# A change to a kernel

A Trainium2 kernel in raw Bass. Each change is traced through the code before it is run; then its result is given, and at the end why.

## The inputs

From the reference program:

~~~python
kernel_name = 'mk_conv_seq_d2_conv_nchw512_6e242d'
~~~

The reference program's inputs, by name, type and shape:

~~~text
x: float32 [2, 512, 48, 48]
L0_conv_gn_w: float32 [512]
L0_conv_gn_b: float32 [512]
L0_conv_qkv_w: float32 [1536, 512]
L0_conv_qkv_b: float32 [1536]
L0_conv_proj_w: float32 [512, 512]
L0_conv_proj_b: float32 [512]
L1_conv_Wq: float32 [576, 512]
L1_conv_Wk: float32 [576, 512]
L1_conv_Wv: float32 [512, 512]
L1_conv_Wout: float32 [512, 512]
L1_conv_bout: float32 [512]
~~~

## The kernel

This version passes the check below. Parts that the changes do not touch are left out, as marked.

~~~python
from contextlib import ExitStack
import concourse.bass as bass
from concourse import mybir
F32 = mybir.dt.float32
ALU = mybir.AluOpType
ACT = mybir.ActivationFunctionType
AX = mybir.AxisListType
P = 128
SIDE = 48
B, C, HW = 2, 512, SIDE * SIDE
T = B * HW
CT = C // P
D = 64
PAIRS = C // (2 * D)
GROUP = C // 32
CH = 384
NCH = T // CH
TT = CH // P
KT = HW // P
JB = HW // CH
KC = KT // 3
NB = B * PAIRS * JB
# ... lines 23 to 29 stand in the diff
PV_COPY_AT, DEN_TURN_AT, DEN_SPREAD_AT, STORE_AT = 4, 3, 4, 4
OUT_AHEAD = {(0, 2): (0,), (0, 3): (1,), (2, 2): (2,), (2, 3): (3,)}
JOIN_BEHIND = 4
def is_block(t, *numbers):
    return isinstance(t, int) and t in numbers
def sb_(ctx, nc, name, shape, dt=F32):
    return ctx.enter_context(nc.sbuf_tensor(name, shape, dt))
def norm_buffers(ctx, nc, psum, x_sb, par, gmat):
    N = B * CT
    gn = {"x": x_sb, "par": par, "gmat": gmat, "mean": psum[:, 6, 0:N], "pvar": psum[:, 7, 0:N],
          "stats": sb_(ctx, nc, "gn_stats", [P, N, JB, 6]), "mv": sb_(ctx, nc, "gn_mv", [P, N, 2])}
    for name in ("dif", "var", "sd", "rstd", "tmp", "scale", "shift"):
        gn[name] = sb_(ctx, nc, f"gn_{name}", [P, N])
    for name in ("parts_done", "tiles_done", "mean_mm", "dev_done", "var_mm", "var_done", "root_done", "step"):
        gn[name + "_sem"] = ctx.enter_context(nc.semaphore(name))
    gn["x_in"] = [[ctx.enter_context(nc.semaphore(f"x_in{n}_{h}")) for h in range(XH)] for n in range(N)]
    return gn
def norm_part(nc, dve, gn, n, j):
    b, c = divmod(n, CT)
    if j % (JB // XH) == 0:
        dve.wait_ge(gn["x_in"][n][j * XH // JB], 16)
# ... lines 51 to 56 left out
def norm_mean(nc, pe, gn, b):
    s = slice(b * CT, (b + 1) * CT)
# ... lines 59 to 61 left out
def norm_variance(nc, pe, gn, b):
    s = slice(b * CT, (b + 1) * CT)
# ... lines 64 to 66 left out
def norm_root(nc, act, gn, b):
    s = slice(b * CT, (b + 1) * CT)
    act.wait_ge(gn["var_done_sem"], b + 1)
    nc.scalar.activation(gn["sd"][:, s], gn["var"][:, s], ACT.Sqrt).then_inc(gn["root_done_sem"], 1)
def norm_scale(nc, dve, gn, b):
    s = slice(b * CT, (b + 1) * CT)
# ... lines 73 to 83 left out
    in_turn(nc.vector.tensor_tensor(tmp, dif, dif, ALU.mult))
    nc.vector.tensor_tensor(var, tmp, gn["mv"][:, s, 1], ALU.add).then_inc(gn["dev_done_sem"], 1)
    dve.wait_ge(gn["var_mm_sem"], b + 1)
    nc.vector.tensor_scalar(var, pvar, GN_EPS, None, ALU.add).then_inc(gn["var_done_sem"], 1)
    dve.wait_ge(gn["root_done_sem"], b + 1)
    dve.wait_ge(gn["var_done_sem"], b + 1)
    in_turn(nc.vector.reciprocal(rs, sd))
    in_turn(nc.vector.tensor_tensor(tmp, rs, rs, ALU.mult))
    in_turn(nc.vector.tensor_tensor(tmp, tmp, var, ALU.mult))
    in_turn(nc.vector.tensor_scalar(tmp, tmp, -0.5, 1.5, ALU.mult, ALU.add))
    in_turn(nc.vector.tensor_tensor(rs, rs, tmp, ALU.mult))
    in_turn(nc.vector.tensor_tensor(scale, rs, gn["par"]["gn_w"], ALU.mult))
    in_turn(nc.vector.tensor_tensor(tmp, scale, mean, ALU.mult))
    in_turn(nc.vector.tensor_tensor(shift, gn["par"]["gn_b"], tmp, ALU.subtract))
    assert done[0] == (b + 1) * NORM_STEPS
def first_norm_stage(nc, gn, x_d, small, weights, w_in):
    with ExitStack() as ctx:
# ... lines 101 to 103 left out
        def _(sp):
            def load_x(n):
                b, c = divmod(n, CT)
                for h in range(XH):
                    tokens = slice(b * HW + h * HW // XH, b * HW + (h + 1) * HW // XH)
# ... lines 109 to 133 left out
def out_projection(nc, bank, w, att):
    for c in range(CT):
        mm = nc.tensor.matmul(bank, w[c], att[:, c, :], start=(c == 0), stop=(c == CT - 1))
    return mm
def qkv_stage(nc, name, psum, bufs, weights, w_in, qkv, first, stored, norm=None, out_proj=None):
    with ExitStack() as ctx:
        def sem(n):
            return ctx.enter_context(nc.semaphore(f"{name}_{n}"))
        xc, att, res, qk, vo = bufs["xc"], bufs["att"], bufs["res"], bufs["qk"], bufs["vo"]
        emb, bias, bv = qkv["emb"], qkv["bias"], qkv["bv"]
        if out_proj:
            att_in = [out_proj["early"]["att_in"], out_proj["early"]["att_in1"]]
            res_in = [out_proj["early"]["res_in"], sem("res_in1")]
        xc_ready = sem("xc_ready")
        out_mm = sem("out_mm")
        qk_mm = sem("qk_mm")
        v_mm = sem("v_mm")
        qk_out = sem("qk_out")
        qk_read = sem("qk_read") if emb else qk_out
        v_done = sem("v_done")
        q_stored, k_stored, v_stored, x_stored = stored["q"], stored["k"], stored["v"], stored["x"]
        emb_mm, emb_copied = sem("emb_mm"), sem("emb_copied")
        block = ctx.enter_context(nc.Block())
        MT = 2 * CT
        def qk_bank(m):
            return psum[:, m % 4, 0:CH]
        def v_bank(p, tt):
            return psum[:, 4 + (TT * p + tt) % 2, 0:C]
        def out_bank(m):
            return psum[:, 6 + m % 2, 0:CH]
# ... lines 164 to 172 left out
        def emb_rows(i, m):
            return bufs["emb_parts"][:, m, bass.ds(i % JB * (CH // SIDE), CH // SIDE)].unsqueeze(2)\
                .broadcast_to([P, CH // SIDE, SIDE])
        def emb_cols(m):
            return bufs["emb_parts"][:, m, SIDE:2 * SIDE].unsqueeze(1).broadcast_to([P, CH // SIDE, SIDE])
        @block.sync
        def _(sp):
# ... lines 180 to 185 left out
            def load_first():
                sp.wait_ge(q_stored, 16 * JB)
                sp.wait_ge(k_stored, 16 * JB)
                for p in range(2):
                    sp.dma_start(first["qst"][p][:, :], qkv["qk"][0, :, p * CH:(p + 1) * CH])\
                        .then_inc(first["q_in"][p], 16)
                for c in range(KC):
                    sp.dma_start(first["kst"][:, c * CH:(c + 1) * CH], qkv["qk"][CT, :, c * CH:(c + 1) * CH])\
                        .then_inc(first["k_in"][c], 16)
# ... lines 195 to 198 left out
            def pair(it, last):
                for p in range(2):
# ... lines 201 to 212 left out
                    for half, stored in ((0, q_stored), (1, k_stored)):
                        sp.wait_ge(qk_out, MT * i + CT * (half + 1))
                        sp.dma_start(qkv["qk"].rearrange("m p t -> p m t")[:, half * CT:(half + 1) * CT, tokens(i)],
                                     qk[half][:, :, :]).then_inc(stored, 16)
# ... lines 217 to 221 left out
        def _(pe):
# ... lines 223 to 234 left out
            if emb:
                pe.wait_ge(w_in[emb["w_at"]], 16)
                pe.wait_ge(w_in[emb["x_at"]], 16)
                for m in range(MT):
                    mm = nc.tensor.matmul(psum[:, 4 + m // 4, (m % 4) * P:(m % 4) * P + 2 * SIDE],
                                          emb["w"][:, m * P:(m + 1) * P], emb["x"][:, :], start=True, stop=True)
                mm.then_inc(emb_mm, 1)
            def pair(it, last):
                for p in range(2):
                    i = 2 * it + p
                    pe.wait_ge(xc_ready, CT * (i + 1))
                    for m in range(MT):
# ... lines 247 to 252 left out
                        for c in range(CT):
                            mm = nc.tensor.matmul(qk_bank(m), qkv["w"][:, c, m * P:(m + 1) * P], xc[p][:, c, :],
                                                  start=(c == 0), stop=(c == CT - 1))
                        mm.then_inc(qk_mm, 1)
# ... lines 257 to 264 left out
                    for tt in range(TT):
# ... lines 266 to 269 left out
                        for c in range(CT):
                            mm = nc.tensor.matmul(v_bank(p, tt), xc[p][:, c, tt * P:(tt + 1) * P], qkv["wv"][:, c, :],
                                                  start=(c == 0), stop=(c == CT - 1))
                        mm.then_inc(v_mm, 1)
# ... lines 274 to 277 left out
        def _(act):
            if emb:
                act.wait_ge(emb_mm, 1)
                nc.scalar.activation(bufs["emb_parts"][:, :, :].rearrange("p (a m) t -> p a m t", a=2),
                                     psum[:, 4:6, :].rearrange("p a (m t) -> p a m t", m=4)[:, :, :, 0:2 * SIDE],
                                     ACT.Copy).then_inc(emb_copied, 1)
            def pair(it, last):
                for p in range(2):
                    i = 2 * it + p
                    for m in range(MT):
                        half, mt = divmod(m, CT)
                        if mt == 0 and not is_block(i, 0):
# ... lines 290 to 293 left out
                    if norm and is_block(i, 1):
                        norm_root(nc, act, norm, 1)
# ... lines 296 to 298 left out
        def _(dve):
            def input_chunk(i, p):
                if out_proj:
                    dve.wait_ge(res_in[p], 16 * (i // 2 + 1))
                if not is_block(i, 0, 1):
# ... lines 304 to 306 left out
                for c in range(CT):
                    if out_proj:
                        if is_block(i, 0):
# ... lines 310 to 312 left out
                        d = nc.vector.scalar_tensor_tensor(out=xc[p][:, c, :],
                                                           in0=psum[:, c, 0:CH] if is_block(i, 0) else out_bank(c),
                                                           scalar=out_proj["bias"][:, c:c + 1], in1=res[p][:, c, :],
                                                           op0=ALU.add, op1=ALU.add)
                    else:
                        n = bass.ds(i // JB * CT + c, 1)
                        d = nc.vector.tensor_scalar(xc[p][:, c, :], norm["x"][:, c, tokens(i)], norm["scale"][:, n],
                                                    norm["shift"][:, n], ALU.mult, ALU.add)
                    d.then_inc(xc_ready, 1)
            def add_cols(i, m):
                half, mt = divmod(m, CT)
                dve.wait_ge(qk_read, MT * i + m + 1)
                nc.vector.tensor_tensor(image(qk[half][:, mt, :]), image(qk[half][:, mt, :]), emb_cols(m), ALU.add)\
# ... lines 326 to 329 left out
            def pair(it, last):
                for p in range(2):
                    i = 2 * it + p
                    for m in range(MT):
                        half, mt = divmod(m, CT)
                        if emb:
                            if mt == 0 and not is_block(i, 0):
                                dve.wait_ge((q_stored, k_stored)[half], 16 * i)
                            dve.wait_ge(qk_mm, MT * i + m + 1)
                            nc.vector.tensor_tensor(image(qk[half][:, mt, :]), image(qk_bank(m)), emb_rows(i, m),
                                                    ALU.add).then_inc(qk_read, 1)
# ... lines 341 to 344 left out
                        if norm and is_block(i, 1):
                            for k in range(m * CT * JB // MT, (m + 1) * CT * JB // MT):
                                norm_part(nc, dve, norm, CT + k // JB, k % JB)
                    if norm and is_block(i, 1):
                        norm_tiles(nc, dve, norm, 1)
                    if not (last and p == 1):
                        input_chunk(i + 1, 1 - p)
                    if norm and is_block(i, 1):
                        norm_scale(nc, dve, norm, 1)
                    for tt in range(TT):
                        if tt == 0 and not is_block(i, 0, 1):
                            dve.wait_ge(v_stored[p], 16 * it)
                        dve.wait_ge(v_mm, TT * i + tt + 1)
                        if bv is not None and is_block(i, 0):
                            dve.wait_ge(w_in[qkv["bv_at"]], 16)
                        if bv is not None:
                            d = nc.vector.tensor_tensor(vo[p][:, tt, :], v_bank(p, tt), bv[:, :], ALU.add)
# ... lines 362 to 365 left out
def output_stage(nc, name, psum, bufs, early, bias, att_d, res_d, out_d):
    with ExitStack() as ctx:
        def sem(n):
            return ctx.enter_context(nc.semaphore(f"{name}_{n}"))
        xc, att, res = bufs["xc"], bufs["att"], bufs["res"]
        w, w_in = early["w"], early["w_in"]
        att_in = [early["att_in"], early["att_in1"]]
        res_in = [early["res_in"], sem("res_in1")]
        out_mm, summed = sem("out_mm"), sem("summed")
        stored = [sem(f"stored{p}") for p in range(2)]
# ... lines 376 to 378 left out
        def bank(p, m):
            return psum[:, CT * p + m, 0:CH]
        @block.sync
        def _(sp):
            sp.dma_start(res[1][:, :, :], rows(res_d, 1)).then_inc(res_in[1], 16)
            with sp.Fori(0, NCH // 2 - 1) as it:
                for p in range(2):
                    i = 2 * it + p
                    sp.wait_ge(out_mm, CT * (i + 1))
                    sp.dma_start(att[p][:, :, :], rows(att_d, i + 2)).then_inc(att_in[p], 16)
# ... lines 389 to 391 left out
        def _(act):
            with act.Fori(0, NCH // 2) as it:
                for p in range(2):
                    act.wait_ge(summed, CT * (2 * it + p + 1))
                    act.dma_start(rows(out_d, 2 * it + p), xc[p][:, :, :]).then_inc(stored[p], 16)
            for p in range(2):
                act.wait_ge(stored[p], 16 * (NCH // 2))
        @block.tensor
        def _(pe):
            pe.wait_ge(w_in, 16)
            def pair(it):
                for p in range(2):
                    i = 2 * it + p
                    if is_block(i, 0):
# ... lines 406 to 409 left out
                    if not is_block(i, 0, 1):
# ... lines 411 to 418 left out
        def _(dve):
            def pair(it):
                for p in range(2):
                    i = 2 * it + p
                    dve.wait_ge(res_in[p], 16 * (it + 1))
                    if not is_block(i, 0, 1):
                        dve.wait_ge(stored[p], 16 * it)
                    for m in range(CT):
                        dve.wait_ge(out_mm, CT * i + m + 1)
                        nc.vector.scalar_tensor_tensor(out=xc[p][:, m, :], in0=bank(p, m), scalar=bias[:, m:m + 1],
                                                       in1=res[p][:, m, :], op0=ALU.add, op1=ALU.add)\
                            .then_inc(summed, 1)
# ... lines 431 to 443 stand in the diff
        v_in = [sem(f"v_in{c}") for c in range(KC)]
        scored = sem("scored")
        copied = sem("copied")
        maxed = sem("maxed")
        folded = sem("folded")
        turned = sem("turned")
        reduced = sem("reduced")
        broadcast = sem("broadcast")
        mx_ready = sem("mx_ready")
        dve_shifted, pool_shifted = sem("dve_shifted"), sem("pool_shifted")
        exp_done = sem("exp_done")
        paired = sem("paired")
        weighed, pv_done = sem("weighed"), sem("pv_done")
# ... lines 457 to 462 stand in the diff
        def slot(t, s):
            return KT * t + s + 1
        def scored_count(g):
            return 2 * KT + g
        def pv_count(t, c):
            return 2 * KC + KC * t + c + 1
        def maxed_count(t, s):
            return (KT - 2) * t + s - 1
        def group(t, c):
            return KC * t + c + 1
        def before(t, n):
            return isinstance(t, int) and t < n
        def live(t):
            return not isinstance(t, int) or 0 <= t < NB
        def last(t):
            return isinstance(t, int) and t == NB - 1
        def s_banks(k):
# ... lines 480 to 491 stand in the diff
        def shift_part(engine, par, c, q0, q1):
            x = prob[par][:, :, 3 * c:3 * c + 3, q0:q1]
            m = mx[par][:, :, q0:q1].unsqueeze(2).broadcast_to([P, 2, 3, q1 - q0])
            return engine.tensor_tensor(x, x, m, ALU.subtract)
        def blocks(engine, body):
            for t in range(4):
                body(t, t % 2)
            with engine.Fori(0, (NB - 4) // 2) as it:
                for p in range(2):
                    body(2 * it + 4 + p, p)
            for t in range(NB, NB + 3):
                body(t, t % 2)
        @block.sync
        def _(sp):
            sp.wait_ge(stored_before["v"][0], 16 * (NCH // 2))
            sp.wait_ge(stored_before["v"][1], 16 * (NCH // 2))
            sp.wait_ge(stored_before["q"], 16 * NCH)
            sp.wait_ge(stored_before["k"], 16 * NCH)
            def loads(b, hp):
                pair = b * PAIRS + hp
                for j in range(JB):
                    t = pair * JB + j
                    if not before(t, 2):
                        sp.wait_ge(scored, scored_count(slot(t - 2, KT - 1)))
                        sp.dma_start(
                            qst[j % 2][:, :],
                            qk_d[bass.ds(hp, 1), :, bass.ds(b * HW + j * CH, CH)].rearrange("m p t -> p (m t)"))\
                            .then_inc(q_in[j % 2], 16)
                    if j == 0 and not before(t, 1):
                        for c in range(KC):
                            sp.wait_ge(scored, scored_count(slot(t - 1, 3 * c + 2)))
                            sp.dma_start(
                                kst[:, c * CH:(c + 1) * CH],
                                qk_d[bass.ds(PAIRS + hp, 1), :, bass.ds(b * HW + c * CH, CH)]
                                .rearrange("m p t -> p (m t)")).then_inc(k_in[c], 16)
                    if j == 1:
                        for c in range(KC):
                            sp.wait_ge(pv_done, pv_count(t - 2, c))
                            sp.dma_start(
                                vst[:, 3 * c:3 * c + 3, :],
                                v_d[bass.ds(b * HW + c * CH, CH), bass.ds(hp * P, P)]
# ... lines 533 to 537 left out
            for p in range(2):
                sp.wait_ge(stored[p], 16 * (NB // (2 * B)))
            for dst, src, signal in next_loads:
                sp.dma_start(dst, src).then_inc(signal, 16)
        @block.tensor
        def _(pe):
            pe.sem_inc(scored, 2 * KT)
            pe.sem_inc(pv_done, 2 * KC)
            def bank_free(t, c, k):
                if c > 0 or not before(t, 1):
                    pe.wait_ge(copied, slot(t, 3 * (c - 1) + k) if live(t) else slot(NB - 1, KT - 1))
                if c == BROADCAST_AT + 1 and not before(t, 1) and live(t - 1):
                    pe.wait_ge(mx_ready, 3 * (t - 1) + k + 1)
# ... lines 551 to 560 stand in the diff
                    for r in range(3):
                        mm = nc.tensor.transpose(psum[:, 2 * r + e, CH:512], fold[:, e, r * P:(r + 1) * P], ident)
                mm.then_inc(turned, 1)
            def broadcast_max(t, c):
                for r in range(3):
                    bank_free(t + 1, c, r)
                    pe.wait_ge(reduced, 3 * t + r + 1)
                    for e in range(2):
                        mm = nc.tensor.transpose(psum[:, 2 * r + e, CH:512],
                                                 mcol[:, e, r:r + 1].broadcast_to([P, P]), ident)
                mm.then_inc(broadcast, 1)
# ... lines 572 to 583 stand in the diff
                    pe.wait_ge(q_in[par], 16 * (t // 2 + 1))
                if k == 0:
                    pe.wait_ge(k_in[c], 16 * (t // JB + 1))
                for e in range(2):
                    rows = slice(e * D, (e + 1) * D)
                    mm = nc.tensor.matmul(psum[:, 2 * k + e, 0:CH], kst[rows, (3 * c + k) * P:(3 * c + k + 1) * P],
                                          qst[par][rows, :], start=True, stop=True, tile_position=(e * D, 0))
                mm.then_inc(scored, 1)
            def weigh(t, par, c):
                if c == 0 and not before(t, 1):
                    pe.wait_ge(pv_copied, t)
                pe.wait_ge(v_in[c], 16 * (t // JB + 1))
                pe.wait_ge(exp_done, 2 * group(t, c))
                for kt in range(3 * c, 3 * c + 3):
                    for d in range(0, P, 32):
                        mm = nc.tensor.matmul(psum[d:d + 32, 6, 0:CH], vst[:, kt, d:d + 32],
                                              prob[par][:, d // D, kt, :], start=(kt == 0), stop=(kt == KT - 1),
                                              tile_position=(0, d))
                if c == KC - 1:
                    mm.then_inc(weighed, 1)
            def add_keys(t, par, c):
                if c == 0 and not before(t, 1):
                    pe.wait_ge(den_copied, t)
# ... lines 607 to 611 left out
                for n, tiles in enumerate(rounds):
                    for i, tile in enumerate(tiles):
                        r = i * P // len(tiles)
                        mm = nc.tensor.matmul(psum[r:r + 32, 7, 0:CH], ones[:, :], tile, start=(c == 0 and n == 0),
                                              stop=(c == KC - 1 and (n == len(rounds) - 1 or r % D > 0)), tile_position=(0, r))
                mm.then_inc(pv_done, 1)
            def first_out_tiles(tiles):
                pe.wait_ge(ahead["w_in"], 16)
                pe.wait_ge(ahead["att_in"], 16)
                for m in tiles:
                    w = [ahead["w"][:, c, m * P:(m + 1) * P] for c in range(CT)]
                    out_projection(nc, psum[:, m, 0:CH], w, ahead["att"]).then_inc(ahead["out_mm"], 1)
            def body(t, par):
                for c in range(KC):
# ... lines 626 to 636 stand in the diff
                            bank_free(t, c, k)
                            scores(t, par, c, k)
                    if c == TURN_AT and not before(t, 1) and live(t - 1):
                        bank_free(t, c, 2)
                        turn(t - 1)
                    tv, pv, cv = behind(t, par, c, PV_LAG)
                    if live(tv):
                        weigh(tv, pv, cv)
                    if not live(t) and (t - NB, c) in OUT_AHEAD:
                        bank_free(t, c, 2)
                        first_out_tiles(OUT_AHEAD[t - NB, c])
                    if live(tv):
# ... lines 649 to 651 left out
        def _(act):
            def copy(t, par, s):
                c, k = divmod(s, 3)
                if s < 3:
                    act.wait_ge(scored, scored_count(slot(t, s)))
                else:
                    act.wait_ge(maxed, maxed_count(t, s))
                if c == TURN_AT and not before(t, 1):
                    act.wait_ge(reduced, 3 * (t - 1) + k + 1)
                if not before(t, 2):
                    act.wait_ge(pv_done, pv_count(t - 2, c))
                nc.scalar.activation(prob[par][:, :, s, :], s_banks(k)[:, :, 0:CH], ACT.Copy).then_inc(copied, 1)
            def copy_max(t, par, r):
                if r == 0:
                    act.wait_ge(broadcast, t + 1)
                    if not before(t, 2):
                        act.wait_ge(dve_shifted, group(t - 2, KC - 1))
                        act.wait_ge(pool_shifted, group(t - 2, KC - 1))
                nc.scalar.activation(mx[par][:, :, r * P:(r + 1) * P], s_banks(r)[:, :, CH:512], ACT.Copy)\
                    .then_inc(mx_ready, 1)
            def exponential(t, par, c, e):
                act.wait_ge(dve_shifted, group(t, c))
                if not last(t):
# ... lines 675 to 708 stand in the diff
                        if c == BROADCAST_AT and not before(t, 1) and live(t - 1):
                            copy_max(t - 1, 1 - par, k)
                    for e in range(2):
# ... lines 712 to 722 stand in the diff
            act.wait_ge(stored_before["k"], 16 * NCH)
            if stored_before["x"]:
# ... lines 725 to 730 stand in the diff
        def _(pool):
            def body(t, par):
                for c in range(KC):
                    if c == 0:
                        pool.wait_ge(mx_ready, 3 * (t + 1))
                    pool.wait_ge(copied, slot(t, 3 * c + 2))
                    pool.wait_ge(dve_shifted, group(t, c))
                    if c == JOIN_BEHIND and live(t + 2):
                        pool.wait_ge(maxed, maxed_count(t + 2, 2))
                    shift_part(nc.gpsimd, par, c, SHIFT_DVE[c], CH).then_inc(pool_shifted, 1)
            with pool.Fori(0, NB // 2 - 1) as it:
                for par in range(2):
                    body(2 * it + par, par)
            body(NB - 2, 0)
        @block.vector
        def _(dve):
            def reduce(t, r):
                dve.wait_ge(turned, t + 1)
                if not before(t, 1):
                    dve.wait_ge(broadcast, t)
                nc.vector.tensor_reduce(mcol[:, :, r], s_banks(r)[:, :, CH:512], AX.X, ALU.max).then_inc(reduced, 1)
            def maximum(t, par, s):
                r = run[s % 2]
                dve.wait_ge(scored, scored_count(slot(t, s)))
                if s == 3:
                    dve.wait_ge(copied, slot(t, 2))
# ... lines 757 to 761 left out
            def join_copies(t, par):
                dve.wait_ge(copied, slot(t, 1))
                if not before(t, 1):
# ... lines 765 to 767 left out
            def fold_slots(t):
                dve.wait_ge(maxed, maxed_count(t, KT - 1))
                if not before(t, 1):
                    dve.wait_ge(turned, t)
                nc.vector.tensor_tensor(fold[:, :, :], run[0][:, :, :], run[1][:, :, :], ALU.max).then_inc(folded, 1)
            def pair_tiles(t, par, c):
                dve.wait_ge(exp_done, 2 * group(t, c))
                if c >= 2 or not before(t, 1):
                    dve.wait_ge(pv_done, pv_count(t, c - 2))
                nc.vector.tensor_tensor(two_tiles[c % 2][:, :, :], prob[par][:, :, 3 * c, :],
                                        prob[par][:, :, 3 * c + 1, :], ALU.add).then_inc(paired, 1)
            def shift(t, par, c):
                if c == 0:
# ... lines 781 to 824 stand in the diff
                            maximum(t, par, 3 * c + k)
                    if c == KC - 1 and live(t):
                        fold_slots(t)
                    ts, ps, cs = behind(t, par, c, SHIFT_LAG)
                    if live(ts):
                        shift(ts, ps, cs)
            blocks(dve, body)
def program(nc, x, params, qkv_w, qkv_bv, proj_w, w1, w1v, w1e, wout, emb, consts, out):
    def dram(name, shape, dt=F32):
        return nc.dram_tensor(name, shape, dt, kind="Internal").ap()
    qk_d = dram("qk_scratch", (2 * CT, P, T))
# ... lines 836 to 841 stand in the diff
        par_sb = sb_(ctx, nc, "par_sb", [P, 2 * CT + 2 * CT + CT + CT])
        ones, gmat, ident = const_sb[:, 0:32], const_sb[:, 32:32 + P], const_sb[:, 32 + P:32 + 2 * P]
        par = {"gn_w": par_sb[:, 0:CT], "gn_b": par_sb[:, CT:2 * CT], "qkv_b": par_sb[:, 2 * CT:4 * CT],
               "proj_b": par_sb[:, 4 * CT:5 * CT], "bout": par_sb[:, 5 * CT:6 * CT]}
        kst = sb_(ctx, nc, "kst", [P, HW])
        qst = [sb_(ctx, nc, f"qst{i}", [P, CH]) for i in range(2)]
        first = [{"kst": kst, "qst": qst,
                  "k_in": [ctx.enter_context(nc.semaphore(f"k_in{c}_{layer}")) for c in range(KC)],
                  "q_in": [ctx.enter_context(nc.semaphore(f"q_in{p}_{layer}")) for p in range(2)]}
                 for layer in range(2)]
        stored = {stage: {"q": ctx.enter_context(nc.semaphore(f"q_stored_{stage}")),
                          "k": ctx.enter_context(nc.semaphore(f"k_stored_{stage}")),
                          "v": [ctx.enter_context(nc.semaphore(f"v_stored{p}_{stage}")) for p in range(2)],
                          "x": [ctx.enter_context(nc.semaphore(f"x_stored{p}_{stage}")) for p in range(2)]
# ... lines 856 to 858 left out
        def chunk_bufs(c2, stage, early, qkv):
            def two(name, shape):
                return [sb_(c2, nc, f"{name}{i}_{stage}", shape) for i in range(2)]
            def second(name):
                return sb_(c2, nc, f"{name}1_{stage}", [P, CT, CH])
            return {"xc": two("xc", [P, CT, CH]),
                    "att": [early["att"], early["att1"]] if early else None,
                    "res": [early["res"], second("resc")] if early else None,
                    "qk": two("qk", [P, CT, CH]) if qkv else None,
                    "vo": two("vo", [P, TT, C]) if qkv else None}
        def rows(d, i):
            return d.rearrange("(c p) t -> p c t", p=P)[:, :, i * CH:(i + 1) * CH]
        def early_loads(c1, stage, w, res_d):
            early = {"w": sb_(c1, nc, f"wo_{stage}", [P, CT, C]), "att": sb_(c1, nc, f"attc0_{stage}", [P, CT, CH]),
                     "att1": sb_(c1, nc, f"attc1_{stage}", [P, CT, CH]),
                     "res": sb_(c1, nc, f"resc0_{stage}", [P, CT, CH])}
            for signal in ("w_in", "att_in", "res_in", "out_mm", "att_in1"):
                early[signal] = c1.enter_context(nc.semaphore(f"{signal}_{stage}"))
            return early, [(early["w"][:, :, :], weights(w), early["w_in"]),
                           (early["att"][:, :, :], rows(att_d, 0), early["att_in"]),
                           (early["att1"][:, :, :], rows(att_d, 1), early["att_in1"]),
                           (early["res"][:, :, :], rows(res_d, 0), early["res_in"])]
        def attention(layer, next_loads, ahead, stored_before):
            with ExitStack() as c2:
                def two(name, shape, dt=F32):
                    return [sb_(c2, nc, f"{name}{i}_{layer}", shape, dt) for i in range(2)]
                bufs = {"vst": sb_(c2, nc, f"vst_{layer}", [P, KT, P]), "prob": two("prob", [P, 2, KT, CH]),
                        "run": two("run", [P, 2, CH]), "fold": sb_(c2, nc, f"fold_{layer}", [P, 2, CH]),
# ... lines 887 to 897 stand in the diff
            x_sb = sb_(c1, nc, "x_sb", [P, CT, T])
            wq = sb_(c1, nc, "wq0", [P, CT, 3 * C])
            bv = sb_(c1, nc, "bv0", [P, C])
            gn = norm_buffers(c1, nc, psum, x_sb, par, gmat)
            w = weights(qkv_w)
            w_in = semaphores(c1, "l0", 4)
            first_norm_stage(nc, gn, x, [(const_sb[:, :], consts), (par_sb[:, :], params)],
                             [(wq[:, :, 0:C], w[:, :, 0:C]), (wq[:, :, C:2 * C], w[:, :, C:2 * C]), (wq[:, :, 2 * C:3 * C], w[:, :, 2 * C:3 * C]),
                              (bv[:, :], qkv_bv.partition_broadcast(P))], w_in)
            qkv_stage(nc, "l0", psum, chunk_bufs(c1, "l0", None, True), [], w_in,
                      {"w": wq[:, :, 0:2 * C], "w_at": (0, 1), "wv": wq[:, :, 2 * C:3 * C], "wv_at": 2,
                       "bias": par["qkv_b"], "bv": bv, "bv_at": 3, "emb": None, "qk": qk_d, "v": v_d}, first[0], stored["l0"], norm=gn)
        with ExitStack() as c1:
            early, loads = early_loads(c1, "l1", proj_w, x)
            we = sb_(c1, nc, "we1", [P, 2 * C])
            em = sb_(c1, nc, "em1", [P, 2 * SIDE])
            we_in, em_in, wq_in, wk_in, wv_in = semaphores(c1, "l1", 5)
            attention(0, [(we[:, :], w1e, we_in), (em[:, :], emb, em_in)] + loads, early, stored["l0"])
            wq = sb_(c1, nc, "wq1", [P, CT, 2 * C])
            wv = sb_(c1, nc, "wv1", [P, CT, C])
            bufs = chunk_bufs(c1, "l1", early, True)
            bufs["emb_parts"] = sb_(c1, nc, "emb_parts", [P, 2 * CT, 2 * SIDE])
            qkv_stage(nc, "l1", psum, bufs,
# ... lines 921 to 923 left out
                      {"w": wq, "w_at": (3, 4), "wv": wv, "wv_at": 5, "bias": None, "bv": None,
                       "emb": {"w": we, "w_at": 0, "x": em, "x_at": 1}, "qk": qk_d, "v": v_d}, first[1], stored["l1"],
                      out_proj={"w": early["w"], "w_at": 2, "bias": par["proj_b"], "att": att_d, "res": x,
                                "dst": h_d, "early": early})
        with ExitStack() as c1:
            early, loads = early_loads(c1, "l2", wout, h_d)
            attention(1, loads, early, stored["l1"])
            output_stage(nc, "l2", psum, chunk_bufs(c1, "l2", early, False), early, par["bout"], att_d, h_d, out)
# ... lines 932 to 949 left out
def kernel(x, L0_conv_gn_w, L0_conv_gn_b, L0_conv_qkv_w, L0_conv_qkv_b, L0_conv_proj_w, L0_conv_proj_b,
# ... lines 951 to 956 left out
    qkv_w = np.asarray(L0_conv_qkv_w).reshape(8, D, 3, C).transpose(3, 2, 0, 1).reshape(C, 3 * C)
    qkv_b = np.asarray(L0_conv_qkv_b).reshape(8, D, 3).transpose(2, 0, 1).reshape(3 * C)
    wqk = np.concatenate([np.asarray(L1_conv_Wq), np.asarray(L1_conv_Wk)], 1)
    we = np.zeros((P, 2 * C), np.float32)
    we[0:D] = wqk[C:C + D]
# ... lines 962 to 981 left out
~~~

## The check

Each version is built for the chip and then run in the instruction-level simulator with its race detector on. The run must end, and the outputs must be finite and agree with the reference within bounds. A version can fail by a data race, a semaphore race, a deadlock, NaN or inf, wrong values, a read of memory that it has not written, or a refusal by the build. The simulator fills memory that was never written with NaN and refuses most reads of bytes that still belong to an earlier tile.

## Change 1, to the kernel above

~~~diff
--- before.py
+++ after.py
@@ -23,7 +23,7 @@
 SCALE = float(D) ** -0.5
 GN_EPS = 1e-5
 NORM_STEPS = 10
-XH = 2
+XH = 1
 SHIFT_DVE = [208, 208, 208, 304, 208, 208]
 SHIFT_LAG, EXP_LAG, PAIR_LAG, PV_LAG = 8, 9, 11, 11
 TURN_AT, BROADCAST_AT = 0, 1
@@ -431,13 +431,14 @@
             pair(0)
             with dve.Fori(1, NCH // 2) as it:
                 pair(it)
-def attention_stage(nc, name, psum, bufs, qk_d, v_d, att_d, next_loads, ahead, first, stored_before):
+def attention_stage(nc, name, psum, bufs, qk_d, v_d, att_d, next_loads, ahead, first, stored_before, den_d, inv_d):
     with ExitStack() as ctx:
         def sem(n):
             return ctx.enter_context(nc.semaphore(f"{name}_{n}"))
         kst, qst, vst, prob = first["kst"], first["qst"], bufs["vst"], bufs["prob"]
         run, fold, mx, mcol = bufs["run"], bufs["fold"], bufs["mx"], bufs["mcol"]
         den, dsum, dcol, dwide = bufs["den"], bufs["dsum"], bufs["dcol"], bufs["dwide"]
+        parts, inv = bufs["parts"], bufs["inv"]
         pvr, ob, two_tiles = bufs["pvr"], bufs["ob"], bufs["two_tiles"]
         ones, ident = bufs["ones"], bufs["ident"]
         q_in, k_in = first["q_in"], first["k_in"]
@@ -457,6 +458,8 @@
         den_copied, pv_copied = sem("den_copied"), sem("pv_copied")
         den_turned, den_summed, inverted = sem("den_turned"), sem("den_summed"), sem("inverted")
         widened, spread = sem("widened"), sem("spread")
+        den_stored, parts_in = sem("den_stored"), sem("parts_in")
+        inv_stored, inv_in = sem("inv_stored"), sem("inv_in")
         normed = sem("normed")
         stored = [sem(f"stored{p}") for p in range(2)]
         block = ctx.enter_context(nc.Block())
@@ -480,12 +483,10 @@
             return psum[:, 2 * k:2 * k + 2, :]
         pv_bank = psum[:, 6, 0:CH]
         den_bank = psum[:, 7, 0:CH]
-        def turned_den(t):
-            if live(t + 3):
-                return psum[:, 0:3, CH:512]
-            return psum[:, 4, 0:CH].rearrange("p (r x) -> p r x", r=3)
-        def spread_part(t, r):
-            return psum[:, r, CH:512] if live(t + 3) else psum[:, 5, r * P:(r + 1) * P]
+        def draining(t):
+            return isinstance(t, int) and t >= NB
+        def tail_count(t):
+            return t - (NB - 4)
         def behind(t, par, c, lag):
             d = (lag - c + KC - 1) // KC
             return t - d, (par + d) % 2, c - lag + d * KC
@@ -551,10 +552,10 @@
                 if c > BROADCAST_AT + 1 and not live(t) and live(t - 1):
                     pe.wait_ge(mx_ready, 3 * t)
             def spare_free(t, c):
-                if c == DEN_TURN_AT + 1 and not before(t, 3) and live(t - 3):
-                    pe.wait_ge(den_summed, 2 * (t - 2))
-                if c == DEN_SPREAD_AT + 1 and not before(t, 3) and live(t - 3):
-                    pe.wait_ge(normed, 3 * (t - 2))
+                if c == DEN_TURN_AT + 1 and draining(t):
+                    pe.wait_ge(den_summed, t - 2)
+                if c == DEN_SPREAD_AT + 1 and draining(t):
+                    pe.wait_ge(normed, t - 2)
             def turn(t):
                 pe.wait_ge(folded, t + 1)
                 for e in range(2):
@@ -572,12 +573,12 @@
             def turn_den(t):
                 pe.wait_ge(den_copied, t + 1)
                 for r in range(3):
-                    mm = nc.tensor.transpose(turned_den(t)[:, r, :], den[:, r * P:(r + 1) * P], ident)
+                    mm = nc.tensor.transpose(psum[:, 4, r * P:(r + 1) * P], den[:, r * P:(r + 1) * P], ident)
                 mm.then_inc(den_turned, 1)
             def spread_den(t):
-                pe.wait_ge(widened, t + 1)
+                pe.wait_ge(widened, tail_count(t))
                 for r in range(3):
-                    mm = nc.tensor.transpose(spread_part(t, r), dwide[:, r, :], ident)
+                    mm = nc.tensor.transpose(psum[:, 5, r * P:(r + 1) * P], dwide[:, r, :], ident)
                 mm.then_inc(spread, 1)
             def scores(t, par, c, k):
                 if c == 0 and k == 0:
@@ -626,11 +627,11 @@
                     spare_free(t, c)
                     if c == BROADCAST_AT and not before(t, 1) and live(t - 1):
                         broadcast_max(t - 1, c)
-                    if c == DEN_TURN_AT and not before(t, 3) and live(t - 3):
-                        bank_free(t, c, 1)
+                    if c == DEN_TURN_AT and draining(t):
+                        bank_free(t, c, 2)
                         turn_den(t - 3)
-                    if c == DEN_SPREAD_AT and not before(t, 3) and live(t - 3):
-                        bank_free(t, c, 1)
+                    if c == DEN_SPREAD_AT and draining(t):
+                        bank_free(t, c, 2)
                         spread_den(t - 3)
                     if live(t):
                         for k in range(3):
@@ -675,34 +676,60 @@
                     act.wait_ge(pool_shifted, group(t, c))
                 x = prob[par][:, e, 3 * c:3 * c + 3, :]
                 nc.scalar.activation(x, x, ACT.Exp, scale=SCALE).then_inc(exp_done, 1)
-            def copy_weighted(t):
+            def copy_weighted(t, par):
                 act.wait_ge(weighed, t + 1)
-                if not before(t, 1):
-                    act.wait_ge(normed, 3 * t)
-                nc.scalar.activation(pvr[:, :], pv_bank, ACT.Copy).then_inc(pv_copied, 1)
+                if not before(t, 2):
+                    act.wait_ge(normed, t - 1)
+                nc.scalar.activation(pvr[par][:, :], pv_bank, ACT.Copy).then_inc(pv_copied, 1)
             def copy_den(t):
                 act.wait_ge(pv_done, pv_count(t, KC - 1))
-                if not before(t, 1):
-                    act.wait_ge(den_turned, t)
+                if is_block(t, NB - 2, NB - 1):
+                    act.wait_ge(den_turned, tail_count(t - 1))
+                elif not before(t, 1):
+                    act.wait_ge(den_stored, 16 * t)
                 nc.scalar.activation(den[:, :], den_bank, ACT.Copy).then_inc(den_copied, 1)
             def widen(t):
                 act.wait_ge(inverted, t + 1)
-                if not before(t, 1):
-                    act.wait_ge(spread, t)
+                if t > NB - 3:
+                    act.wait_ge(spread, tail_count(t - 1))
                 nc.scalar.activation(dwide.rearrange("p r (e i) -> p r e i", e=2),
                                      dcol[:, :, :].unsqueeze(3).broadcast_to([P, 3, 2, D]), ACT.Copy)\
                     .then_inc(widened, 1)
+            def store_den(t, par):
+                act.wait_ge(den_copied, t + 1)
+                act.dma_start(den_d[par], den[0:P:32, :]).then_inc(den_stored, 16)
+            def load_parts(t, par):
+                act.wait_ge(den_stored, 16 * (t + 1))
+                if not before(t, 1):
+                    act.wait_ge(den_summed, t)
+                act.dma_start(parts[:, :], den_d[par].rearrange("x (r p) -> p (x r)", p=P),
+                              allow_slow_non_contiguous=True).then_inc(parts_in, 16)
+            def store_inverse(t, par):
+                act.wait_ge(inverted, t + 1)
+                act.dma_start(inv_d[par].rearrange("r e p -> p (r e)"), dcol[:, :, :].rearrange("p r e -> p (r e)"),
+                              allow_slow_non_contiguous=True).then_inc(inv_stored, 16)
+            def load_inverse(t, par):
+                act.wait_ge(inv_stored, 16 * (t + 1))
+                if not before(t, 1):
+                    act.wait_ge(normed, t)
+                for e in range(2):
+                    act.dma_start(inv[e * D:(e + 1) * D, :].rearrange("i (r p) -> i r p", p=P),
+                                  inv_d[par, :, e, :].partition_broadcast(D)).then_inc(inv_in, 16)
             def store(t, par):
                 pair = t // JB
                 pair_row, j_off = (pair % PAIRS) * P, (pair // PAIRS) * HW + (t % JB) * CH
-                act.wait_ge(normed, 3 * (t + 1))
+                act.wait_ge(normed, t + 1)
                 act.dma_start(att_d[bass.ds(pair_row, P), bass.ds(j_off, CH)], ob[par][:, :])\
                     .then_inc(stored[par], 16)
             def body(t, par):
                 for c in range(KC):
                     te, pe_, ce = behind(t, par, c, EXP_LAG)
+                    if c == 0 and live(t) and not before(t, 3):
+                        load_parts(t - 3, 1 - par)
+                    if c == 2 and not before(t, 4) and live(t - 1):
+                        load_inverse(t - 4, par)
                     for k in range(3):
-                        if k == 2 and c == DEN_TURN_AT and not before(t, 3) and live(t - 3):
+                        if k == 2 and c == DEN_TURN_AT and draining(t):
                             widen(t - 3)
                         if live(t):
                             copy(t, par, 3 * c + k)
@@ -712,11 +739,17 @@
                         if live(te):
                             exponential(te, pe_, ce, e)
                         if e == 0 and c == PV_COPY_AT and not before(t, 2) and live(t - 2):
-                            copy_weighted(t - 2)
+                            copy_weighted(t - 2, par)
                     if c == PV_COPY_AT and not before(t, 2) and live(t - 2):
                         copy_den(t - 2)
-                    if c == STORE_AT and not before(t, 3) and live(t - 3):
+                    if c == STORE_AT and not before(t, 4) and live(t - 1):
+                        store(t - 4, par)
+                    if c == STORE_AT and draining(t):
                         store(t - 3, 1 - par)
+                    if c == KC - 1 and live(t) and not before(t, 2):
+                        store_den(t - 2, par)
+                    if c == KC - 1 and live(t) and not before(t, 3):
+                        store_inverse(t - 3, 1 - par)
             act.wait_ge(stored_before["v"][0], 16 * (NCH // 2))
             act.wait_ge(stored_before["v"][1], 16 * (NCH // 2))
             act.wait_ge(stored_before["q"], 16 * NCH)
@@ -725,6 +758,7 @@
                 act.wait_ge(stored_before["x"][0], 16 * (NCH // 2))
                 act.wait_ge(stored_before["x"][1], 16 * (NCH // 2))
             blocks(act, body)
+            act.wait_ge(den_stored, 16 * (NB - 2))
             for p in range(2):
                 act.wait_ge(stored[p], 16 * (NB // 2))
         @block.gpsimd
@@ -781,44 +815,60 @@
                     dve.wait_ge(mx_ready, 3 * (t + 1))
                 dve.wait_ge(copied, slot(t, 3 * c + 2))
                 shift_part(nc.vector, par, c, 0, CH if last(t) else SHIFT_DVE[c]).then_inc(dve_shifted, 1)
-            def sum_den(t, k):
-                parts = slice(0, 2) if k == 0 else slice(2, 3)
-                dve.wait_ge(den_turned, t + 1)
-                if live(t + 3):
-                    dve.wait_ge(scored, scored_count(slot(t + 3, 3 * DEN_TURN_AT + k)))
+            def sum_parts(t):
+                dve.wait_ge(parts_in, 16 * (t + 1))
                 if not before(t, 1):
                     dve.wait_ge(inverted, t)
-                groups = turned_den(t).rearrange("p r (e o i) -> p r e o i", e=2, o=2)[:, parts, :, :, 0]
-                nc.vector.tensor_reduce(dsum[:, parts, :], groups, AX.X, ALU.add).then_inc(den_summed, 1)
-            def invert(t):
-                dve.wait_ge(den_summed, 2 * (t + 1))
+                nc.vector.tensor_reduce(dsum[:, :, :], parts[:, :].rearrange("p (e o r) -> p r e o", e=2, o=2), AX.X,
+                                        ALU.add).then_inc(den_summed, 1)
+            def invert_parts(t):
+                dve.wait_ge(den_summed, t + 1)
                 if not before(t, 1):
-                    dve.wait_ge(widened, t)
+                    dve.wait_ge(inv_stored, 16 * t)
                 nc.vector.reciprocal(dcol[:, :, :], dsum[:, :, :]).then_inc(inverted, 1)
-            def norm(t, par, r):
-                q = slice(r * P, (r + 1) * P)
-                dve.wait_ge(spread, t + 1)
-                if live(t + 3):
-                    dve.wait_ge(scored, scored_count(slot(t + 3, 3 * DEN_SPREAD_AT + r // 2)))
+            def norm_loaded(t, par):
+                dve.wait_ge(inv_in, 32 * (t + 1))
                 dve.wait_ge(pv_copied, t + 1)
                 if not before(t, 2):
                     dve.wait_ge(stored[par], 16 * (t // 2))
-                nc.vector.tensor_tensor(ob[par][:, q], spread_part(t, r), pvr[:, q], ALU.mult).then_inc(normed, 1)
+                nc.vector.tensor_tensor(ob[par][:, :], inv[:, :], pvr[par][:, :], ALU.mult).then_inc(normed, 1)
+            def sum_turned(t):
+                dve.wait_ge(den_turned, tail_count(t))
+                dve.wait_ge(inverted, t)
+                turned_den = psum[:, 4, 0:CH].rearrange("p (r e o i) -> p r e o i", r=3, e=2, o=2)
+                nc.vector.tensor_reduce(dsum[:, :, :], turned_den[:, :, :, :, 0], AX.X, ALU.add).then_inc(den_summed, 1)
+            def invert_turned(t):
+                dve.wait_ge(den_summed, t + 1)
+                if t == NB - 3:
+                    dve.wait_ge(inv_stored, 16 * t)
+                else:
+                    dve.wait_ge(widened, tail_count(t - 1))
+                nc.vector.reciprocal(dcol[:, :, :], dsum[:, :, :]).then_inc(inverted, 1)
+            def norm_spread(t, par):
+                dve.wait_ge(spread, tail_count(t))
+                dve.wait_ge(pv_copied, t + 1)
+                dve.wait_ge(stored[par], 16 * (t // 2))
+                nc.vector.tensor_tensor(ob[par][:, :], psum[:, 5, 0:CH], pvr[par][:, :], ALU.mult).then_inc(normed, 1)
             def body(t, par):
                 for c in range(KC):
                     tp, pp, cp = behind(t, par, c, PAIR_LAG)
                     if live(tp) and not last(tp):
                         pair_tiles(tp, pp, cp)
+                    if c == 3 and not before(t, 4) and live(t - 1):
+                        norm_loaded(t - 4, par)
+                    if c == DEN_TURN_AT and draining(t):
+                        sum_turned(t - 3)
+                        invert_turned(t - 3)
+                    if c == DEN_SPREAD_AT and draining(t):
+                        norm_spread(t - 3, 1 - par)
                     for k in range(3):
+                        if c == 4 and live(t) and not before(t, 3):
+                            if k == 1:
+                                sum_parts(t - 3)
+                            if k == 2:
+                                invert_parts(t - 3)
                         if c == TURN_AT and not before(t, 1) and live(t - 1):
                             reduce(t - 1, k)
-                        if c == DEN_TURN_AT and k < 2 and not before(t, 3) and live(t - 3):
-                            sum_den(t - 3, k)
-                            if k == 1:
-                                invert(t - 3)
-                        if c == DEN_SPREAD_AT and k < 2 and not before(t, 3) and live(t - 3):
-                            for r in ((0, 1), (2,))[k]:
-                                norm(t - 3, 1 - par, r)
                         if c == 1 and k == 0 and live(t):
                             join_copies(t, par)
                         if c > 0 and live(t):
@@ -836,6 +886,8 @@
     v_d = dram("v_scratch", (T, C))
     att_d = dram("att_scratch", (C, T))
     h_d = dram("h_scratch", (C, T))
+    den_d = dram("den_scratch", (2, 4, CH))
+    inv_d = dram("inv_scratch", (2, 3, 2, P))
     with ExitStack() as ctx:
         psum = ctx.enter_context(nc.psum_tensor("psum", [P, 8, 512], F32))
         const_sb = sb_(ctx, nc, "const_sb", [P, 32 + 2 * P])
@@ -887,11 +939,12 @@
                         "mx": two("mx", [P, 2, CH]), "mcol": sb_(c2, nc, f"mcol_{layer}", [P, 2, 3]),
                         "den": sb_(c2, nc, f"den_{layer}", [P, CH]), "dsum": sb_(c2, nc, f"dsum_{layer}", [P, 3, 2]),
                         "dcol": sb_(c2, nc, f"dcol_{layer}", [P, 3, 2]),
-                        "dwide": sb_(c2, nc, f"dwide_{layer}", [P, 3, P]), "pvr": sb_(c2, nc, f"pvr_{layer}", [P, CH]),
+                        "dwide": sb_(c2, nc, f"dwide_{layer}", [P, 3, P]), "pvr": two("pvr", [P, CH]),
+                        "parts": sb_(c2, nc, f"parts_{layer}", [P, 12]), "inv": sb_(c2, nc, f"inv_{layer}", [P, CH]),
                         "ob": two("ob", [P, CH]), "two_tiles": two("two_tiles", [P, 2, CH]),
                         "ones": ones, "ident": ident}
                 attention_stage(nc, f"att{layer}", psum, bufs, qk_d, v_d, att_d, next_loads, ahead,
-                                first[layer], stored_before)
+                                first[layer], stored_before, den_d, inv_d)
         def semaphores(c1, stage, n):
             return [c1.enter_context(nc.semaphore(f"w_in{i}_{stage}")) for i in range(n)]
         with ExitStack() as c1:
~~~

### Trace

1. The diff, in order.
- `XH` goes from 2 to 1: one `x_in` semaphore per input tile.
- New arguments `den_d` and `inv_d`; new buffers `parts`, `inv`; new semaphores `den_stored`, `parts_in`, `inv_stored`, `inv_in`.
- `turned_den` and `spread_part` go; `draining` and `tail_count` come.
- PE: `spare_free`, `turn_den` and `spread_den` run only when draining, in banks 4 and 5.
- ACT: `pvr` is doubled; the waits in `copy_weighted`, `copy_den` and `widen` change. `store_den`, `load_parts`, `store_inverse` and `load_inverse` are added, as are a late store and a final wait on `den_stored`.
- DVE: `sum_parts`, `invert_parts`, `norm_loaded`, and the tail forms `sum_turned`, `invert_turned`, `norm_spread`.
- Program: DRAM `den_scratch` (2,4,384) and `inv_scratch` (2,3,2,128), plus the SBUF buffers.

2. `XH`. JB = 6. `j % (JB // XH) == 0` now holds only at j = 0, with index `j * XH // JB` = 0. `load_x` covers all HW tokens with h = 0. The rest of the load is left out; the printed indices agree.

3. Ranges. NB = 48. Bodies T = 0..3 and 48..50 are Python ints; 4..47 are loop expressions, for which `live` is true and `before` and `draining` are false. `load_parts(t - 3)` runs for T = 3..47, tiles 0..44. `store_inverse` covers 0..44. `load_inverse(t - 4)` and `norm_loaded(t - 4)` run for T = 4..48, tiles 0..44. The PE path takes 45, 46, 47 at T = 48, 49, 50, with `tail_count` 1, 2, 3. `store_den(t - 2)` runs for T = 2..47, tiles 0..45, 46 stores, equal to the final wait `16 * (NB - 2)`. Tile 45 is therefore both stored to DRAM and turned by the PE.

4. Layout. `den[0:P:32, :]` takes rows 0, 32, 64, 96, which are (e, o), as the old `i` = 0 view did. `"x (r p) -> p (x r)"` has x step 384 and r step 128, so it merges into 12 steps of 128. `parts` read as `"p (e o r) -> p r e o"` matches it and reduces over o into [P,3,2]. In `inv_d`, r steps 256 and e steps 128, which merge too. `inv` rows e*64.. receive head e. Partitions come from dim 0 of every SBUF operand. The layout holds.

5. Is DRAM scratch overwritten while it is read? `store_den(t)` at T = t+2, c = 5 rewrites the half read by `load_parts(t-2)`. At T = t+2, c = 0, `load_parts(t-1)` waited `den_summed` >= t-1, so `sum_parts(t-2)` had passed `parts_in`. Closed. `store_inverse(t)` at T = t+3, c = 5 follows `load_inverse(t-1)` at c = 2, which waited `normed` >= t-1, after `inv_in` 32(t-1). Closed.

6. Counts of DMA semaphores. `inv_in` gains 32 per tile from two DMAs, and its wait is `32 * (t + 1)`; the next pair waits `normed` t + 1. `parts_in` has one DMA in flight, held by `den_summed` t. For tiles up to 45, `den_stored` has one in flight, because `copy_den(t)` waits `16 * t`. No partial fill can meet a wait.

7. `pvr[par]`. `copy_weighted(t)` waits `normed` t-1, so norm(t-2) is done. At T = 48, tile 46 needs `normed` 45, met by `norm_loaded(44)` at c = 3. At T = 49, tile 47 needs 46, met by `norm_spread(45)`. `norm_spread(45, 1)` reads `pvr[1]`, written at T = 47. Sound.

8. Deadlock in the steady state. DVE at T, c = 3 waits `inv_in` from ACT at T, c = 2. ACT up to there needs, among others, `maxed` for slots that DVE passed by c = 2, and `inv_stored` from T-1. DVE at c = 4 waits `parts_in` from ACT c = 0; ACT at c = 5 waits `inverted` from DVE c = 4. No cycle. At T = 48: PE turns 45 at c = 3, DVE sums and inverts at c = 3, ACT widens at c = 3, k = 2, PE spreads at c = 4, DVE norms at c = 4, and PE at c = 5 waits `normed` 46. `norm_spread(45)` waits `stored[1]` >= 16*22, from tiles 1..43. No cycle.

9. PSUM banks 4 and 5 in the tail. `bank_free(48, 3, 2)` waits for all copies and, by the c > 2 line, `mx_ready` 144. Bank 4 is rewritten at T = 49 only after `spare_free` waited `den_summed` 46; bank 5 after `normed` 46. `OUT_AHEAD` uses banks 0..3. Free of conflict.

10. `dsum`, `dcol`, `dwide`. `sum_turned` waits `inverted` t. `invert_turned(45)` waits `inv_stored` 16*45, so the DMA of tile 44 has read `dcol`; 46 and 47 wait `widened` 1 and 2. `widen(46)` waits `spread` 1. All closed.

11. `den`, a single buffer. Its readers are `store_den` (tiles 0..45) and `turn_den` (45..47). `copy_den(45)` waits `den_stored` 16*45: closed. Is the read by `store_den(45)` finished before `copy_den(46)` writes? At T = 47, c = 5, ACT issues `act.dma_start(den_d[par], den[0:P:32, :]).then_inc(den_stored, 16)`, bringing the count to 16*46. At T = 48, c = 4, `copy_den(46)` takes `is_block(t, NB - 2, NB - 1)` and waits only `act.wait_ge(den_turned, tail_count(t - 1))`, i.e. `den_turned` >= 1. That increment follows `turn_den(45)`, which waits `den_copied` 46, not the DMA. The `elif` with `den_stored` is skipped.

12. Could another wait carry it? `den_stored` is waited at 16*45 by `load_parts(44)` and by `copy_den(45)`. `load_parts(45)` would need `live(48)`, false. The next wait is `act.wait_ge(den_stored, 16 * (NB - 2))` after `blocks`, later than the overwrite. Issue on the ACT queue does not help: the Trainium skill's DMA page makes the full completion semaphore the ordering an author has. So the DMA read of rows 0, 32, 64, 96 and the ACT write of all of `den` are unordered. The stored value is never loaded, so the numbers survive; the accesses still conflict.

13. Space in attention 0, bytes per partition: 13536 shared, 26624 early, 4480 for `we` and `em`, and 152184 for the attention buffers with 3120 new. The sum is 196824, under about 208 KiB. It fits. The four new semaphores per attention stage are not counted here against the 256 on the core, of which some are reserved.

14. Weighing. Values, counts, banks and progress hold. The one fault is the missing order between `store_den(45)` and `copy_den(46)`, in both layers and on every run. In time they are most of a block apart, so only a detector that judges by semaphore order reports it; that leaves some chance of a pass. The forecast is a data race on `den` in the tail of the first attention stage.

Verdict before the run: it fails with a data race (chance of passing: 23 in 100).

### Result

The version passed the check.

## Why change 1 passed

A near version failed with a semaphore race:

~~~text
SemaphoreRace: The program ends on core 0 but no engine of the core is ordered after these semaphore increments. Wait for each on core 0 before the program ends (a plain Pool drain also waits for Pool's own DMAs):
  semaphore $192 att0_den_stored: Activation (I-3706) (incremented it to 736)
  semaphore $241 att1_den_stored: Activation (I-8615) (incremented it to 736)
~~~

From that version to this one:

~~~diff
--- before.py
+++ after.py
@@ -759,4 +759,5 @@
                 act.wait_ge(stored_before["x"][1], 16 * (NCH // 2))
             blocks(act, body)
+            act.wait_ge(den_stored, 16 * (NB - 2))
             for p in range(2):
                 act.wait_ge(stored[p], 16 * (NB // 2))
~~~

The riskiest place is the single buffer `den` at the tail. `store_den(45)` reads it by DMA, and `copy_den(46)` waits only for `den_turned`.

An indirect chain orders the two. In body 47, at `c == KC - 1`, ACT issues `store_den(45)` and then `store_inverse(44)`. In body 48, `load_inverse(44)` waits `inv_stored` 16 * 45, and `copy_den(46)` comes later on ACT.

`store_inverse` walks 128 partitions, so by the Trainium skill's DMA page it runs on all 16 engines. Each engine's increment lands only after that engine's earlier writes. The full count therefore covers whichever engines the four-row store used, and its reads are over. This rule is the skill page's. The checker reported no data race on `den`, so it presumably holds the two accesses ordered, but its rule is not printed. It does not count the `den_stored` increment as covered by this chain: the near version has the same chain, and its message still leaves the increment to 736 unordered.

The near version lacks `act.wait_ge(den_stored, 16 * (NB - 2))`. Its message names `den_stored` at 736 = 16 * 46, the increment of tile 45. `load_parts` stops at tile 44 and `copy_den(46)` skips the `den_stored` branch, so no other wait reaches 736. The rule, from the message, is that some engine must be ordered after each such increment before the program ends. The added line does that in both layers.

On a chip. No chip run of this version is shown, and a pass in the simulator leaves that open.

The trace in hindsight. The forecast was wrong. Step 12 failed: "So the DMA read of rows 0, 32, 64, 96 and the ACT write of all of `den` are unordered."

It looked only for waits on `den_stored` and assumed that no other semaphore could carry the order. The printed body shows `store_inverse(t - 3, 1 - par)` issued right after `store_den(t - 2, par)`. `load_inverse` then waits `inv_stored` before `copy_den(46)`.

The step also took the DMA page's general caution and passed over its narrower statement on strongly ordered increments and on how many engines a transfer uses. Issue order alone does not order the ACT write after the DMA's read; a wait for the full count of a later DMA from the same issuing engine that includes the same engines does.

Step 14's "on every run" falls with it, as does its remark that the two are apart only in time. Step 11's reading of the skipped branch is right. Step 3 rightly matched 46 stores to the final wait, but did not say that this wait alone covers the last increment. The space sum in step 13, 196824 bytes, recounts correctly. No second fault was named.

To carry over. When a DMA's own semaphore is not waited before its source is rewritten, check whether a later DMA from the same issuing engine, spread over at least the engines that the first one used, has its full count waited first. Check separately that the last increment of each DMA semaphore has a wait before the program ends.
